# A change to a kernel

A Trainium2 kernel in raw Bass. Each change is traced through the code before it is run; then its result is given, and at the end why.

## The kernel

This version passes the check below. Parts that the changes do not touch are left out, as marked.

~~~python
import concourse.bass as bass
from concourse import mybir
from contextlib import ExitStack
def vit_tower(nc, x0, x1, x2, w0t, w1t, w2t, b012, wft, bf, idx0, idx1, idx2, w_qkv, w_out, b_out, ln_g, ln_b,
              wrt, ew1, eb1, ew2, eb2, c_ident, c_tri, c_interp1, c_interp2, c_iota, out):
    fp32, bf16, i32, u32 = mybir.dt.float32, mybir.dt.bfloat16, mybir.dt.int32, mybir.dt.uint32
    ALU, ACT, AX = mybir.AluOpType, mybir.ActivationFunctionType, mybir.AxisListType
    ds = bass.ds
    P = 128
    B, T, E = out.shape
    TT = T // P
    NT = B * TT
    GP = 16
    C0, C1, C2 = (a.shape[1] // B for a in (x0, x1, x2))
    T1, T2 = idx1.shape[0] // GP, idx2.shape[0] // GP
    EM = w0t.shape[1]
    KH = E // 2
    HD, HEADS = 16, E // 16
    U, HU = 4, HEADS // 4
    HH = HEADS // 2
    G, GU = HEADS // 4, 4
    TURN, READY = (1, 0, 3, 2), (2, 4, 4)
    NPART = 3
    QPART, KPART = (0, 1, 2, 0, 1, 0), (0, 0, 0, 1, 1, 2)
    KS = len(QPART) * HD
    KM = KS + NPART
    X0, X1, X2 = GP * C0, GP * C1, GP * C2
    QC = 2 * E // P
    STAGE = (slice(0, 2), slice(2, QC))
    RUNS = {0: ((0, 0, P), (1, 0, E - P), (1, E - P, P)), 1: ((2, 0, P),)}
    NX1, NX2 = X1 // KH, X2 // P
    G1, B2 = GP // NX1, P // T2
    assert X0 + T2 + T1 == P
    NE, _, FF = ew1.shape
    FC = FF // P
    TOPK = 2
    PAIRS = TOPK * NT
    NTILE = PAIRS + NE - 1
    SEEN = 11
    NEARLY = 15
    assert TOPK * TT * SEEN - (NE - 1) >= NEARLY and NEARLY % 3 == 0
    NREST = NTILE - NEARLY
    NLANE, BY3, SHIFT = NREST // 4, 171, 9
    assert all(n * BY3 >> SHIFT == n // 3 for n in range(P))
    SEG = P + NT * P
    RW, PR = E + 16, 16
    OFF = 2 * NT * P + P + 2 * P * PR
    EPS = 1e-5
    SCALE = 1.0 / HD ** 0.5
    slot_d = nc.dram_tensor("slot_rows", (NE * SEG + P * PR, RW), fp32).ap()
    g1_d = nc.dram_tensor("level1_patches", (idx1.shape[0], x1.shape[1]), fp32).ap()
    g2_d = nc.dram_tensor("level2_patches", (idx2.shape[0], x2.shape[1]), fp32).ap()
    o2_d = nc.dram_tensor("level2_rows", (B * T2, E), fp32).ap()
    qk_d = nc.dram_tensor("qk_parts", (2, 2, NPART, E, T), bf16).ap()
    RT, HC, NK = P // 2, FC // 2, 2 * E // P
    assert NK * RT == E and NK == 3
    NW = 3
    NTOK, FIRST = NT * P, NT * P + P
    pair_d = nc.dram_tensor("pair_rows", (2 * OFF, E), fp32).ap()
    ctx = ExitStack()
    with ctx:
        def sb(name, shape, dt=fp32):
            return ctx.enter_context(nc.sbuf_tensor(name, shape, dt))
        def ps(name, shape):
            return ctx.enter_context(nc.psum_tensor(name, shape, fp32))
        def sem(name):
            return ctx.enter_context(nc.semaphore(name))
        ident = sb("ident", [P, P])
        ident16 = sb("ident16", [P, P], bf16)
        tri = sb("tri", [P, P])
        tri16 = sb("tri16", [P, P], bf16)
        ones16 = sb("ones16", [P, P], bf16)
        ones = sb("ones", [P, P])
        mhalf = sb("mhalf", [P, TT])
        epsc = sb("epsc", [P, TT])
        warm = sb("warm", [P, 1])
        w0s = sb("w0s", [X0, EM])
        w1s = sb("w1s", [KH, NX1, EM])
        w2s = sb("w2s", [P, NX2, EM])
        wf = sb("wf", [EM, 3, E])
        bcol = sb("bcol", [EM, 3])
        brep = sb("brep", [EM, 3, P])
        bf_b = sb("bf_b", [P, E])
        wT = sb("wT", [EM, X2 + X1 + X0])
        w1f = sb("w1f", [KH, NX1, E])
        w0f = sb("w0f", [X0, E])
        hbias = sb("hbias", [P, E])
        hl = sb("hl", [P, T])
        wqkv = sb("wqkv", [KH, 2, 3 * E])
        wo = sb("wo", [KH + 1, 2, E])
        wr = sb("wr", [KH, 2, NE])
        lng_b = sb("lng_b", [P, E])
        lnb_b = sb("lnb_b", [P, E])
        i0 = sb("i0", [P, TT, GP], i32)
        i1 = sb("i1", [P, T1 * GP // P], i32)
        i2 = sb("i2", [P, T2 * GP // P], i32)
        n_shared, n_pixels = 17800, 5840
        shared = sb("shared", [P, n_shared])
        pixels = sb("pixels", [P, n_pixels])
        def carve(memory, size):
            at = [0]
            def part(shape, dt=fp32):
                n = 1
                for d in shape[1:]:
                    n *= d
                if dt == bf16:
                    n //= 2
                a = memory[0:shape[0], at[0]:at[0] + n]
                at[0] += n
                assert at[0] <= size
                if dt != fp32:
                    a = a.bitcast(dt)
                names = "abcd"[:len(shape) - 1]
                if len(shape) == 2:
                    return a
                return a.rearrange(f"p ({' '.join(names)}) -> p {' '.join(names)}",
                                   **dict(zip(names[1:], shape[2:])))
            return part
        early_pixels = carve(pixels, n_pixels)
        g2 = early_pixels([P, T2 * GP // P, B * C2])
        g1r = early_pixels([P, T1 * GP // P, B * C1])
        g0 = early_pixels([P, TT, GP, B * C0])
        g1 = carve(pixels, n_pixels)([T1, GP, B * C1])
        hrow = carve(pixels, n_pixels)([P, B, E])
        xs0 = sb("xs0", [P, TT, GP, C0])
        hr = sb("hr", [P, NT, E])
# ... lines 127 to 170 left out
        on = sb("on", [P, TT, HEADS, HD])
# ... lines 172 to 184 left out
        xr = [sb(f"xr{p}", [P, TT, TOPK, RW]) for p in range(2)]
        padt = sb("padt", [P, PR, RW])
        x2T = sb("x2T", [KH, 2 * T])
        ex = sb("ex", [P, NT, NE + TOPK])
        cum = sb("cum", [P, 2, TT, NE], bf16)
        adr = [sb(f"adr{p}", [P, TOPK, TT], i32) for p in range(2)]
        x2c = sb("x2c", [P, TT, E])
        b1r = sb("b1r", [NE, FF])
        b1t = sb("b1t", [P, FC, NTILE])
        place_i = sb("place_i", [P, NEARLY], i32)
        early_place = sb("early_place", [P, NEARLY])
        taken = sb("taken", [P, NE + 1])
        pid_i = sb("pid_i", [P, 1], i32)
        pid = sb("pid", [P, 1])
        lane_i = [sb(f"lane_i{k}", [P, 1], i32) for k in range(2)]
        lane = [sb(f"lane{k}", [P, 1]) for k in range(5)]
        place_of = sb("place_of", [P, 1])
        step4 = sb("step4", [P, TT, TOPK])
        iota = sb("iota", [P, P])
        r_gates = sb("r_gates", [P, TOPK, NT])
        r_gate = [r_gates[:, k, :] for k in range(2)]
        tot = sb("tot", [P, NE + 1])
        NB = 4
        late = carve(pixels, n_pixels)
        hT = [late([P, FF]) for p in range(2)]
        ysum = [late([P, E]) for b in range(NB)]
        xt = [late([P, RW]) for b in range(NB)]
        xtT = [late([P, NK, P]) for p in range(2)]
        r_sum = late([P, NT])
        r_tr = [late([P, 4], i32) for k in range(3)]
        r_trf = late([P, 4])
        r_ci = late([P, NE], i32)
        r_ti = late([P, NE], i32)
        r_te = [late([P, NE]) for k in range(2)]
        r_le = late([P, NE])
        r_st = late([P, NE])
        r_e = late([P, 1])
        r_s = late([P, 1])
        r_oh = late([P, NE + 1])
        r_ot = late([P, NE + 1])
        r_t = late([P, 1])
        r_d = late([P, 1])
        r_x4 = late([P, 4])
        r_tfs = late([P, NTILE])
        r_diag = late([P, 3, P])
        rowi = late([P, NTILE], i32)
        offm = late([P, NTILE])
        tab = late([P, NTILE], i32)
        r_new = late([P, NTILE], i32)
        b1e = late([NE, NTILE])
        t_dst = late([P, NTILE], i32)
        seen_c, seen_f, seen_g = (late([P, NE]) for k in range(3))
        seen_le = late([P, NEARLY, NE])
        seen_st = late([P, NEARLY, NE])
        seen_s, seen_x, seen_r = (late([P, NEARLY]) for k in range(3))
        under_q0 = carve(shared, N_QK1 + N_X2 - LIVE)
        w1h = [under_q0([P, NK, FF // 2]) for w in range(NW)]
        w2b = [under_q0([P, FC, E]) for w in range(NW)]
        b2b = [under_q0([P, E]) for w in range(NW)]
        CT, NC = 4, NT // 4
        over_q1 = carve(shared, n_shared)
        over_q1([P, N_QK1 + N_X2])
        part = [over_q1([P, CT, E]) for c in range(12)]
        part += [v[p][:, :, :, :].rearrange("p t h d -> p (t h d)").rearrange("p (t e) -> p t e", e=E) for p in range(2)]
        part += [xr[p][:, :, :, :].rearrange("p t k c -> p (t k c)")[:, 0:CT * E].rearrange("p (t e) -> p t e", e=E)
                 for p in range(2)]
        pair = [part[0:NC], part[NC:2 * NC]]
        BK = ps("BK", [P, 8, 512])
        S, ST, M0, M1 = BK[:, 0:HU, :], BK[:, HU:2 * HU, :], BK[:, 6, :], BK[:, 7, :]
        H = [[BK[:, b + c // HC, c % HC * P:(c % HC + 1) * P] for c in range(FC)] for b in (0, 6)]
        LO, HI = slice(0, RT), slice(RT, P)
        XT = BK[:, 2:4, 0:P].rearrange("p h (s t) -> p h s t", s=2)
        Y = [BK[:, 4 + h, 0:E] for h in range(2)]
        def hidden(t):
            return H[0 if t < NEARLY else (t - NEARLY + 1) % 2]
        names = ("ld_const ld_idx0 ld_idx1 ld_idx2 ga0 ga1 ga2 dve_init pool_init act_xs "
                 "pe_xT pe_h pe_x1T pe_q pe_k pe_v pe_s pe_nmT pe_st pe_pv "
                 "pe_oT pe_onT pe_yat pe_x2T pe_lg act_xT act_x1T act_q act_k act_nmT act_exp "
                 "act_oT act_onT act_x2T dve_max pool_nmp pool_nm dve_on dve_rden act_h dve_st1 dve_mv1 dve_x1 dve_q dve_k pool_q3 pool_k3 act_q2 act_k2 act_v "
                 "act_yb dve_st2 dve_mv2 dve_yn dve_st3 dve_mv3 dve_x2 dve_lg dve_pick dve_ls dve_cnt dve_pr dve_adr act_ex pe_rk act_xc dve_ln pool_vid st_id0 st_id1 pool_rs1 pool_rs2 pool_rs3 "
                 "pe_wT act_wT pe_wf act_wf dve_wf dve_g1 dve_b pe_x2T_ act_x2T_ pe_o2 dve_o2 st_o2 ld_x2 ld_o2 pe_x1T_ act_x1T_ pe_o1 act_o1 st_g2 st_g1 ld_g1 st_qA0 st_qA1 st_qB0 st_qB1 ld_qk0 ld_qk1 ld_mx0 ld_mx1 pool_var1 pool_var2 pool_var3 pool_ln pool_h2 pool_r "
                 "r_dve r_diagd pe_row pe_tot r_tab r_early "
                 "m_x0 m_x1 m_x2 m_x3 m_wa0 m_wa1 m_wa2 m_wb0 m_wb1 m_wb2 m_f0 m_f1 m_f2 m_f3 m_tr m_xT m_s1 m_gelu m_s2 m_y "
                 "m_sc0 m_sc1 m_sc2 m_sc3 ld_p0 ld_p1 ld_p2 ld_p3 ld_p4 ld_p5 ld_p6 ld_p7 c_first c_out c_gated "
                 "out_done dve_lane ld_b1 pe_b1 dve_b1 r_hot").split()
        s = {n: sem(n) for n in names}
        N_QK = 16 * (NPART + len(KPART))
        n_const = 16 * 19
        block = ctx.enter_context(nc.Block())
        LAST, DEFER = B - 1, 3
        def over_images(eng, step, low, high, first, drain=None):
            def present(i):
                return lambda d: 0 <= i + d < B
            def everywhere(d):
                return True
            for i in range(-high, first):
                step(i, i % 2, present(i))
            with eng.Fori(1, B // 2 - 2) as k:
                step(2 * k + first - 2, first % 2, everywhere)
                step(2 * k + first - 1, 1 - first % 2, everywhere)
            for i in range(first + B - 6, LAST if drain else B - low):
                step(i, i % 2, present(i))
            if drain:
                drain()
        def apart(eng):
            eng.wait_ge(s["ld_const"], n_const)
        def half(i, p):
            return (i - p) // 2
        def wait_prev(eng, which, count):
            if not (isinstance(count, int) and count <= 0):
                eng.wait_ge(which, count)
        def moe_loads(sp):
            sp.wait_ge(s["r_early"], 2)
            sp.wait_ge(s["pe_st"], U * LAST)
            def rows(t):
                at = sp.value_load(rowi[0:1, t:t + 1], min_val=0, max_val=NE * SEG + P * PR - P)
                if t == 0:
                    for p in range(2):
                        sp.wait_ge(s[f"st_id{p}"], 16 * TOPK * TT * ((SEEN + 1 - p) // 2) + 16)
                wait_prev(sp, s["m_xT"], t - NB + 1)
                sp.dma_start(xt[t % NB][:, :], slot_d[ds(at, P), :]).then_inc(s[f"m_x{t % NB}"], 16)
            def chosen(t):
                e = sp.value_load(tab[0:1, t:t + 1], min_val=0, max_val=NE - 1)
                new = sp.value_load(r_new[0:1, t:t + 1], min_val=0, max_val=1) if t >= NW else None
                return e, new
            def first(t, e, new):
                w = t % NW
                wait_prev(sp, s["m_s1"], t - NW + 1)
                for h in range(2):
                    sp.dma_start(w1h[w][h * RT:(h + 1) * RT, :, :],
                                 ew1[ds(e, 1), :, h * (FF // 2):(h + 1) * (FF // 2)].rearrange("a (k r) f -> r (a k) f", r=RT),
                                 cond=new) \
                        .then_inc(s[f"m_wa{w}"], 16)
            def second(t, e, new):
                w = t % NW
                wait_prev(sp, s["m_s2"], t - NW + 1)
                sp.dma_start(w2b[w][:, :, :], ew2[ds(e, 1), :, :].rearrange("a (c p) d -> p (a c) d", p=P),
                             cond=new) \
                    .then_inc(s[f"m_wb{w}"], 16)
                wait_prev(sp, s["m_y"], t - NW + 1)
                sp.dma_start(b2b[w][:, :], eb2[ds(e, 1), :].rearrange("a d -> (a d)").partition_broadcast(P),
                             cond=new) \
                    .then_inc(s[f"m_wb{w}"], 16)
            before = chosen(0)
            rows(0)
            rows(1)
            first(0, *before)
            for t in range(1, NTILE):
                if t == NEARLY:
                    second(t - 1, *before)
                    sp.wait_ge(s["r_tab"], 1)
                now = chosen(t)
                first(t, *now)
                if t + 1 < NEARLY:
                    rows(t + 1)
                if t != NEARLY:
                    second(t - 1, *before)
                before = now
            second(NTILE - 1, *before)
            sp.wait_ge(s["r_hot"], 2)
            counts = [sp.value_load(r_tr[2][0:1, m:m + 1], min_val=16 * (PAIRS // NB), max_val=16 * (NTILE // NB + 1))
                      for m in range(NB)]
            for m in range(NB):
                sp.wait_ge(s[f"m_sc{NB - 1 - m}"], counts[m])
            for c in range(NC):
                for k, row in ((0, 0), (1, FIRST)):
                    sp.dma_start(pair[k][c], pair_d[row:row + NTOK, :].rearrange("(p t) e -> p t e", t=NT)
                                 [:, c * CT:(c + 1) * CT, :]).then_inc(s[f"ld_p{c}"], 16)
            for c in range(NC):
                sp.wait_ge(s["c_out"], c + 1)
                sp.dma_start(out.rearrange("b (t p) e -> p (b t) e", p=P)[:, c * CT:(c + 1) * CT, :],
                             hr[:, c * CT:(c + 1) * CT, :]).then_inc(s["out_done"], 16)
            sp.wait_ge(s["out_done"], 16 * NC)
            for b in range(NB):
                sp.wait_ge(s[f"m_sc{b}"], 16 * ((NTILE - b + NB - 1) // NB))
        def early_total(pe):
            nc.tensor.matmul(M0[:, TT * (E + NE):TT * (E + NE) + NE], ones16[:, :], cum[:, SEEN % 2, 0, :], start=True, stop=True) \
                .then_inc(s["pe_tot"], 1)
        def early_b1(pe):
            pe.wait_ge(s["ld_b1"], 16)
            pe.wait_ge(s["r_early"], 3)
            for c in range(FC):
                last = nc.tensor.matmul(M0[:, c * NEARLY:(c + 1) * NEARLY], b1r[:, c * P:(c + 1) * P], b1e[:, 0:NEARLY],
                                        start=True, stop=True)
            last.then_inc(s["pe_b1"], 1)
        def total(pe):
            pe.wait_ge(s["dve_cnt"], B)
            nc.tensor.matmul(M1[:, 0:NE], ones16[:, :], cum[:, B % 2, 0, :], start=True, stop=True).then_inc(s["pe_tot"], 1)
        def table_rows(pe):
            pe.wait_ge(s["r_diagd"], 3)
            nc.tensor.matmul(M1[:, 0:3 * P], ones[:, :], r_diag[:, :, :].rearrange("p k t -> p (k t)"),
                             start=True, stop=True).then_inc(s["pe_row"], 1)
        def late_b1(pe):
            pe.wait_ge(s["r_hot"], 1)
            for c in range(FC):
                last = nc.tensor.matmul(M0[:, c * NREST:(c + 1) * NREST], b1r[:, c * P:(c + 1) * P], b1e[:, NEARLY:NTILE],
                                        start=True, stop=True)
            last.then_inc(s["pe_b1"], 1)
        def t_rows(pe, t):
            r = t % NB
            if t < NEARLY:
                pe.wait_ge(s[f"m_x{r}"], 16 * (t // NB) + 16)
            else:
                pe.wait_ge(s[f"m_f{r}"], 16 * ((t - NEARLY) // NB) + 16)
            wait_prev(pe, s["m_xT"], t)
            for f in range(2):
                for h, k in enumerate((LO, HI)):
                    last = nc.tensor.matmul(XT[:, h, f, :], xt[r][k, f * RT:f * RT + P], ident[k, k],
                                            start=True, stop=True, is_transpose=True)
            last.then_inc(s["m_tr"], 1)
        def t_up(pe, t):
            p, w = t % 2, t % NW
            pe.wait_ge(s["m_xT"], t + 1)
            pe.wait_ge(s[f"m_wa{w}"], 32 * (t // NW) + 32)
            if t == NEARLY:
                pe.wait_ge(s["dve_b1"], 2)
            wait_prev(pe, s["m_gelu"], t if t < NEARLY else t - 1)
            for c in range(HC):
                for k in range(NK):
                    for h, rows in enumerate((LO, HI)):
                        last = nc.tensor.matmul(hidden(t)[h * HC + c], w1h[w][rows, (k + h) % NK, c * P:(c + 1) * P],
                                                xtT[p][rows, k, :], start=(c == 0 and k == 0), stop=(k == NK - 1),
                                                skip_group_check=True)
            last.then_inc(s["m_s1"], 1)
        def t_down(pe, t):
            p, w = t % 2, t % NW
            pe.wait_ge(s["m_gelu"], t + 1)
            pe.wait_ge(s[f"m_wb{w}"], 32 * (t // NW) + 32)
            wait_prev(pe, s["m_y"], t)
            for c in range(FC):
                for h, rows in enumerate((LO, HI)):
                    last = nc.tensor.matmul(Y[h], hT[p][rows, c * P:(c + 1) * P], w2b[w][rows, c, :],
                                            start=(c == 0), stop=(c == FC - 1))
            last.then_inc(s["m_s2"], 1)
        def moe_tensor(pe):
            for t in range(NEARLY, NTILE):
                t_up(pe, t)
                if t + 1 < NTILE:
                    t_rows(pe, t + 1)
                t_down(pe, t - 1)
            t_down(pe, NTILE - 1)
        def t_gelu(act, t):
            p = t % 2
            if t == 0:
                act.wait_ge(s["dve_b1"], 1)
            act.wait_ge(s["m_s1"], t + 1)
            wait_prev(act, s["m_s2"], t - 1)
            for c in range(FC):
                last = nc.scalar.activation(hT[p][:, c * P:(c + 1) * P], hidden(t)[c], ACT.Gelu, bias=b1t[:, c, t:t + 1])
            last.then_inc(s["m_gelu"], 1)
        def moe_scalar(act):
            for t in range(NEARLY, NTILE):
                if t == NEARLY:
                    act.wait_ge(s["dve_b1"], 2)
                t_gelu(act, t)
                if t == NEARLY + NREST // 2:
# ... lines 441 to 445 left out
            for c in range(NC):
                act.wait_ge(s[f"ld_p{c}"], 32)
                for t in range(CT):
                    last = nc.scalar.activation(pair[1][c][:, t, :], pair[1][c][:, t, :], ACT.Copy,
                                                scale=r_gate[1][:, c * CT + t:c * CT + t + 1])
                last.then_inc(s["c_gated"], 1)
# ... lines 452 to 456 left out
        def running(dve, te):
            V = nc.vector
            c, d, sh = 0, 1, 1
            while sh < NE:
                V.tensor_copy(te[d][:, 0:sh], te[c][:, 0:sh])
                then(dve, V.tensor_tensor(te[d][:, sh:NE], te[c][:, sh:NE], te[c][:, 0:NE - sh], ALU.add))
                c, d, sh = d, c, 2 * sh
            return te[c]
        def early_counts(dve):
            dve.wait_ge(s["pe_tot"], 1)
            nc.vector.tensor_scalar(seen_c[:, :], M0[:, TT * (E + NE):TT * (E + NE) + NE], float(-P), None, ALU.add) \
                .then_inc(s["r_early"], 1)
        def early_table(dve):
# ... lines 470 to 480 left out
            V.tensor_scalar(seen_g[:, :], seen_g[:, :], float(NEARLY), 0.0, ALU.add, ALU.max)
            V.tensor_reduce(r_tfs[:, 0:NEARLY], seen_le[:, :, :], AX.X, ALU.add)
# ... lines 483 to 488 left out
            then(dve, V.tensor_scalar(seen_r[:, :], seen_x[:, :], float(P), float(P), ALU.mult, ALU.add))
            V.scalar_tensor_tensor(rowi[:, 0:NEARLY], r_tfs[:, 0:NEARLY], float(SEG), seen_r[:, :], ALU.mult, ALU.add) \
# ... lines 491 to 497 left out
        def table_ends(dve):
            V = nc.vector
            dve.wait_ge(s["pe_tot"], 2)
            V.tensor_scalar(tot[:, 0:NE], M1[:, 0:NE], float(-P), None, ALU.add)
            then(dve, V.tensor_scalar(r_ci[:, :], M1[:, 0:NE], -1.0, None, ALU.add))
            then(dve, V.tensor_scalar(r_ti[:, :], r_ci[:, :], P.bit_length() - 1, None, ALU.arith_shift_right))
            then(dve, V.tensor_tensor(r_te[0][:, :], r_ti[:, :], taken[:, 0:NE], ALU.subtract))
            running(dve, r_te)
        ends = r_te[0]
        def table_places(dve):
            V = nc.vector
            then(dve, V.tensor_scalar(r_le[:, :], ends[:, :], place_of[:, 0:1], None, ALU.is_le))
            V.tensor_tensor(r_st[:, :], r_le[:, :], ends[:, :], ALU.mult)
            then(dve, V.tensor_reduce(r_e[:, :], r_le[:, :], AX.X, ALU.add))
            V.tensor_reduce(r_s[:, :], r_st[:, :], AX.X, ALU.max)
            then(dve, V.tensor_scalar(r_oh[:, :], iota[:, 0:NE + 1], r_e[:, 0:1], None, ALU.is_equal))
            then(dve, V.tensor_tensor(r_ot[:, :], r_oh[:, :], taken[:, :], ALU.mult))
            V.tensor_tensor(r_oh[:, :], r_oh[:, :], tot[:, :], ALU.mult)
            then(dve, V.tensor_reduce(r_d[:, :], r_ot[:, :], AX.X, ALU.add))
            then(dve, V.scalar_tensor_tensor(r_x4[:, 0:1], place_of[:, :], r_s[:, 0:1], r_d[:, :], ALU.subtract, ALU.add))
            V.tensor_scalar(r_x4[:, 1:2], r_x4[:, 0:1], float(P), float(P), ALU.mult, ALU.add)
            then(dve, V.tensor_reduce(r_t[:, :], r_oh[:, :], AX.X, ALU.add))
            then(dve, V.tensor_tensor(r_t[:, :], r_t[:, :], r_x4[:, 1:2], ALU.min))
            V.tensor_tensor(r_x4[:, 2:3], r_x4[:, 1:2], r_t[:, :], ALU.subtract)
            V.scalar_tensor_tensor(r_x4[:, 3:4], r_e[:, :], float(SEG), r_t[:, :], ALU.mult, ALU.add)
            then(dve, V.tensor_scalar(r_e[:, :], r_e[:, :], float(NE - 1), None, ALU.min))
            V.tensor_scalar(r_diag[:, 0, :], ident[:, :], r_e[:, 0:1], None, ALU.mult).then_inc(s["r_diagd"], 1)
            V.tensor_scalar(r_diag[:, 1, :], ident[:, :], r_x4[:, 3:4], None, ALU.mult).then_inc(s["r_diagd"], 1)
            V.tensor_scalar(r_diag[:, 2, :], ident[:, :], r_x4[:, 2:3], None, ALU.mult).then_inc(s["r_diagd"], 1)
        def table_lists(dve):
            V = nc.vector
            dve.wait_ge(s["pe_row"], 1)
            r_tf, r_at, r_dup = (M1[:, k * P:k * P + NREST] for k in range(3))
            V.tensor_copy(rowi[:, NEARLY:NTILE], r_at)
            V.tensor_copy(r_tfs[:, NEARLY:NTILE], r_tf)
            then(dve, V.tensor_copy(tab[:, NEARLY:NTILE], r_tf))
            V.tensor_tensor(r_new[:, NEARLY:NTILE], r_tfs[:, NEARLY:NTILE], r_tfs[:, NEARLY - NW:NTILE - NW], ALU.not_equal) \
                .then_inc(s["r_tab"], 1)
            V.tensor_scalar(b1e[:, NEARLY:NTILE], r_tfs[0:NE, NEARLY:NTILE], pid[0:NE, 0:1], None, ALU.is_equal) \
                .then_inc(s["r_hot"], 1)
            V.tensor_scalar(offm[:, NEARLY:NTILE], r_dup, pid[:, 0:1], float(OFF), ALU.is_gt, ALU.mult)
        def table_bias(dve):
            dve.wait_ge(s["pe_b1"], 2)
            nc.vector.tensor_copy(b1t[:, :, NEARLY:NTILE], M0[:, 0:FC * NREST].rearrange("p (c t) -> p c t", t=NREST)) \
                .then_inc(s["dve_b1"], 1)
        def t_across(dve, t):
            V = nc.vector
            p = t % 2
            dve.wait_ge(s["m_tr"], t + 1)
            if t < NEARLY:
                V.tensor_copy(t_dst[:, t:t + 1], xt[t % NB][:, E:E + 1])
            else:
                V.tensor_tensor(t_dst[:, t:t + 1], xt[t % NB][:, E:E + 1], offm[:, t:t + 1], ALU.add)
            wait_prev(dve, s["m_s1"], t - 1)
            V.tensor_copy(xtT[p][:, 0:2, :].rearrange("p s (h t) -> p s h t", h=2),
                          XT[:, :, :, :].rearrange("p h s t -> p s h t"))
            V.tensor_copy(xtT[p][LO, 2, :].rearrange("p (h t) -> p h t", h=2), XT[HI, :, 1, :])
            V.tensor_copy(xtT[p][HI, 2, :].rearrange("p (h t) -> p h t", h=2), XT[LO, :, 0, :]) \
                .then_inc(s["m_xT"], 1)
        def t_biased(dve, t):
            V = nc.vector
            w, r = t % NW, t % NB
            dve.wait_ge(s["m_s2"], t + 1)
            wait_prev(dve, s[f"m_sc{r}"], 16 * (t // NB))
            then(dve, V.tensor_tensor(ysum[r][:, :], Y[0], b2b[w][:, :], ALU.add))
            V.tensor_tensor(ysum[r][:, :], Y[1], ysum[r][:, :], ALU.add).then_inc(s["m_y"], 1)
        def moe_vector(dve):
            V = nc.vector
            for t in range(NEARLY - 2, NTILE):
                t_biased(dve, t)
                if t + 3 < NTILE:
                    t_across(dve, t + 3)
                if t == NEARLY + 4:
                    then(dve, V.tensor_scalar(r_tr[0][:, :], iota[:, 0:NB], ends[:, NE - 1:NE], float(NEARLY), ALU.add, ALU.add))
                    then(dve, V.tensor_scalar(r_tr[1][:, :], r_tr[0][:, :], 2, None, ALU.arith_shift_right))
                    then(dve, V.tensor_copy(r_trf[:, :], r_tr[1][:, :]))
                    V.tensor_scalar(r_tr[2][:, :], r_trf[:, :], 16.0, None, ALU.mult).then_inc(s["r_hot"], 1)
                if t == NEARLY + NREST // 2 + 2:
                    dve.wait_ge(s["act_ex"], B - DEFER + 1)
                    then(dve, V.tensor_reduce(r_sum[:, :], ex[:, :, 0:NE], AX.X, ALU.add))
                if t == NEARLY + NREST // 2 + 3:
                    then(dve, V.reciprocal(r_gate[0], r_sum[:, :]))
                    V.tensor_tensor(r_gate[1], ex[:, :, NE + 1], r_gate[0], ALU.mult).then_inc(s["r_hot"], 1)
            dve.wait_ge(s["pool_r"], B)
            for c in range(NC):
                dve.wait_ge(s[f"ld_p{c}"], 32)
                for t in range(c * CT, (c + 1) * CT):
                    last = V.scalar_tensor_tensor(hr[:, t, :], pair[0][c][:, t - c * CT, :], r_gate[0][:, t:t + 1],
                                                  hr[:, t, :], ALU.mult, ALU.add)
                last.then_inc(s["c_first"], 1)
                h = hr[:, c * CT:(c + 1) * CT, :]
                dve.wait_ge(s["c_gated"], c + 1)
                dve.wait_ge(s["c_first"], c + 1)
                V.tensor_tensor(h, h, pair[1][c], ALU.add).then_inc(s["c_out"], 1)
        def t_place(pool, t):
            pool.wait_ge(s["m_y"], t + 1)
            nc.gpsimd.indirect_dma_start(pair_d, bass.IndirectOffsetOnAxis(t_dst[:, t:t + 1], 0),
                                         ysum[t % NB][:, :], None).then_inc(s[f"m_sc{t % NB}"], 16)
        def t_fetch(pool, t):
            if t == NEARLY:
                pool.wait_ge(s["r_tab"], 1)
                for p in range(2):
                    pool.wait_ge(s[f"st_id{p}"], 16 * TOPK * TT * B // 2 + 16)
            pool.wait_ge(s["m_xT"], t - NB + 1)
            at = pool.value_load(rowi[0:1, t:t + 1], min_val=0, max_val=NE * SEG + P * PR - P)
            nc.gpsimd.dma_start(xt[t % NB][:, :], slot_d[ds(at, P), :]).then_inc(s[f"m_f{t % NB}"], 16)
        def moe_gpsimd(pool):
            for t in range(NEARLY - 5, NTILE):
                if t + 5 < NTILE:
                    t_fetch(pool, t + 5)
                t_place(pool, t)
        @block.sync
        def _(sp):
            sp.dma_start(i0[:, :, :], idx0.rearrange("(c p g) -> p c g", c=TT, g=GP)).then_inc(s["ld_idx0"], 16)
            sp.dma_start(i2[:, :], idx2.rearrange("(p c) -> p c", p=P)).then_inc(s["ld_idx2"], 16)
            sp.dma_start(i1[:, :], idx1.rearrange("(p c) -> p c", p=P)).then_inc(s["ld_idx1"], 16)
            consts = [
                (ident[:, :], c_ident), (tri[:, :], c_tri), (iota[:, :], c_iota),
                (w0s[:, :], w0t),
                (w1s[:, :, :], w1t.rearrange("(c p) e -> p c e", p=KH)),
                (w2s[:, :, :], w2t.rearrange("(c p) e -> p c e", p=P)),
                *((bcol[:, l:l + 1], b012[l * EM:(l + 1) * EM, :]) for l in range(3)),
                (wf[:, :, :], wft.rearrange("(l e) n -> e l n", l=3)),
                (bf_b[:, :], bf.rearrange("a n -> (a n)").partition_broadcast(P)),
                (hl[X0:X0 + T2, :], c_interp2), (hl[X0 + T2:P, :], c_interp1),
                (wqkv[:, :, :], w_qkv.rearrange("(c p) n -> p c n", p=KH)),
                (wo[0:KH, :, :], w_out.rearrange("(c p) n -> p c n", p=KH)),
                (wo[KH:KH + 1, 1, :], b_out.rearrange("(a n) -> a n", a=1)),
                (wr[:, :, :], wrt.rearrange("(c p) n -> p c n", p=KH)),
                (lng_b[:, :], ln_g.partition_broadcast(P)),
                (lnb_b[:, :], ln_b.partition_broadcast(P)),
            ]
            for dst, src in consts:
                sp.dma_start(dst, src).then_inc(s["ld_const"], 16)
            sp.dma_start(b1r[:, :], eb1).then_inc(s["ld_b1"], 16)
            def a_mx(m, p, v):
                sp.wait_ge(s["act_nmT"], 2 * m + v + 1)
                sp.dma_start(qs[p][KS:KM, v * HH:(v + 1) * HH, :], nmT[:, v, :]).then_inc(s[f"ld_mx{v}"], 16)
            def st_qk(n, p, which):
                apart(sp)
                sp.wait_ge(s["pool_k3" if which else "pool_q3"], n + 1)
                for c, lo, hi in RUNS[which]:
                    at, w = (c * P + lo) % E, (c * P + lo) // E
                    sp.dma_start(qk_d[p, w][:, at:at + hi - lo, :].rearrange("b r t -> r b t"), qk[lo:hi, :, c, :]) \
                        .then_inc(s[f"st_q{'B' if which else 'A'}{p}"], 16)
            def ld_qk(n, p, which):
                m = half(n, p)
                wait_prev(sp, s["pe_st"], U * (n - 1))
                sp.wait_ge(s[f"st_qA{p}"], 48 * m + 48)
                if which:
                    sp.wait_ge(s[f"st_qB{p}"], 16 * m + 16)
                src = qk_d[p, which]
                if which:
                    for at, part in enumerate(KPART):
                        sp.dma_start(ks[p][at * HD:(at + 1) * HD, :, :],
                                     src[part].rearrange("(d h) t -> d h t", d=HD)).then_inc(s[f"ld_qk{p}"], 16)
                    return
                at = 0
                for nq in range(NPART, 0, -1):
                    sp.dma_start(qs[p][at * HD:(at + nq) * HD, :, :],
                                 src[0:nq].rearrange("b (d h) t -> b d h t", d=HD)).then_inc(s[f"ld_qk{p}"], 16)
                    at += nq
            def step(i, p, on):
                q = 1 - p
                if on(1):
                    st_qk(i + 1, q, 0)
                    st_qk(i + 1, q, 1)
                    ld_qk(i + 1, q, 0)
                if on(0):
                    a_mx(i, p, 0)
                if on(1):
                    ld_qk(i + 1, q, 1)
                if on(0):
                    a_mx(i, p, 1)
            rows = g2_d.rearrange("(t g) (b c) -> b t g c", g=GP, c=C2)
            def ld_x2(lo, hi):
                for b in range(lo, hi):
                    at = b % B2 * T2
                    sp.dma_start(x2r[at:at + T2, b // B2, :].rearrange("t (g c) -> t g c", c=C2), rows[b]) \
                        .then_inc(s["ld_x2"], 16)
            sp.wait_ge(s["ga2"], 16 * (T2 * GP // P))
            sp.dma_start(g2_d.rearrange("(p c) n -> p c n", p=P), g2[:, :, :]).then_inc(s["st_g2"], 16)
            sp.wait_ge(s["st_g2"], 16)
            ld_x2(0, B // 4)
            sp.wait_ge(s["ga1"], 16 * (T1 * GP // P))
            sp.dma_start(g1_d.rearrange("(p c) n -> p c n", p=P), g1r[:, :, :]).then_inc(s["st_g1"], 16)
            ld_x2(B // 4, B // 2)
            sp.wait_ge(s["st_g1"], 16)
            sp.dma_start(g1[:, :, :], g1_d.rearrange("(t g) n -> t g n", g=GP)).then_inc(s["ld_g1"], 16)
            ld_x2(B // 2, B)
            sp.wait_ge(s["dve_o2"], 1)
            sp.dma_start(o2_d.rearrange("(k q) e -> q k e", q=P), o2s[:, :, :]).then_inc(s["st_o2"], 16)
            sp.wait_ge(s["st_o2"], 16)
            sp.wait_ge(s["dve_g1"], 1)
# ... lines 692 to 1056 left out
        def _(act):
# ... lines 1058 to 1131 left out
            def f_h(n):
                act.wait_ge(s["pe_h"], n + 1)
                nc.scalar.activation(hr[:, ds(TT * n, TT), :], M0[:, 0:TT * E].rearrange("p (t e) -> p t e", e=E), ACT.Copy) \
# ... lines 1135 to 1228 left out
        def _(dve):
# ... lines 1230 to 1258 left out
            def lanes():
# ... lines 1260 to 1267 left out
                then(V.tensor_scalar(lane_i[0][:, :], pid[:, :], float(BY3), None, ALU.mult))
                then(V.tensor_scalar(lane_i[1][:, :], lane_i[0][:, :], SHIFT, None, ALU.arith_shift_right))
                then(V.tensor_copy(third[:, :], lane_i[1][:, :]))
                then(V.scalar_tensor_tensor(rest[:, :], third[:, :], -3.0, pid[:, :], ALU.mult, ALU.add))
                then(V.scalar_tensor_tensor(at[:, :], rest[:, :], float(NLANE), third[:, :], ALU.mult, ALU.add))
                V.tensor_scalar(tail[:, :], pid[:, :], float(3 * NLANE), None, ALU.is_ge)
                then(V.tensor_tensor(off[:, :], pid[:, :], at[:, :], ALU.subtract))
                then(V.scalar_tensor_tensor(place_of[:, :], off[:, :], tail[:, 0:1], at[:, :], ALU.mult, ALU.add))
            lanes()
            dve.wait_ge(s["pe_wf"], 1)
            nc.vector.tensor_tensor(hbias[:, :], BK[:, 6, E:2 * E], bf_b[:, :], ALU.add)
# ... lines 1279 to 1287 left out
            nc.vector.tensor_tensor(o2s[:, :, :], BK[:, 7, 0:2 * E].rearrange("p (k e) -> p k e", e=E),
                                    hbias[:, :].unsqueeze(1).to_broadcast([P, B // B2, E]), ALU.add) \
# ... lines 1290 to 1304 left out
            def f_hst(n):
# ... lines 1306 to 1308 left out
                norm_stats(lambda t: hr[:, ds(TT * n + t, 1), :].rearrange("p a e -> p (a e)"),
                           st1, mv1, s["dve_st1"], s["dve_mv1"], n)
            def f_x1(n):
                dve.wait_ge(s["pool_rs1"], n + 1)
                wait_prev(dve, s["pe_x1T"], n)
                normalize(lambda t: xn1[:, t, :], lambda t: hr[:, ds(TT * n + t, 1), :].rearrange("p a e -> p (a e)"),
# ... lines 1315 to 1346 left out
            def b_stats(j):
# ... lines 1348 to 1350 left out
                norm_stats(lambda t: hr[:, ds(TT * j + t, 1), :].rearrange("p a e -> p (a e)"),
                           st3, mv3, s["dve_st3"], s["dve_mv3"], j)
            def b_x2(j):
# ... lines 1354 to 1357 left out
                normalize(lambda t: x2c[:, t, :], lambda t: hr[:, ds(TT * j + t, 1), :].rearrange("p a e -> p (a e)"),
# ... lines 1359 to 1379 left out
            def b_count(j, p):
# ... lines 1381 to 1387 left out
                nc.vector.tensor_tensor(cnt[:, :, :], hot[:, 0, :, :], hot[:, 1, :, :], ALU.add).then_inc(s["dve_pick"], 1)
                dve.wait_ge(s["dve_pick"], 5 * j + 4)
                nc.vector.tensor_tensor(cum[:, p, 1, :], cum[:, p, 0, :], cnt[:, 0, :], ALU.add).then_inc(s["dve_pick"], 1)
                dve.wait_ge(s["dve_pick"], 5 * j + 5)
                nc.vector.tensor_tensor(cum[:, 1 - p, 0, :], cum[:, p, 1, :], cnt[:, 1, :], ALU.add) \
                    .then_inc(s["dve_cnt"], 1)
            def b_adr(j, p):
# ... lines 1395 to 1400 left out
                nc.vector.tensor_reduce(rks[:, :, :], prod[:, :, :, :], AX.X, ALU.add).then_inc(s["dve_adr"], 1)
                dve.wait_ge(s[f"st_id{p}"], 16 * TOPK * TT * half(j, p) + 16)
                dve.wait_ge(s["dve_adr"], 2 * j + 1)
                nc.vector.scalar_tensor_tensor(adr[p][:, :, :], ix[:, :, 0:TOPK].rearrange("p t k -> p k t"), float(SEG),
                                               rks[:, :, :], ALU.mult, ALU.add).then_inc(s["dve_adr"], 1)
# ... lines 1406 to 1449 left out
            def b_stats_own(j):
                dve.wait_ge(s["dve_ln"], 3)
                wait_prev(dve, s["pool_rs3"], j)
                norm_stats(lambda t: hr[:, TT * j + t, :], st3, mv3, s["dve_st3"], s["dve_mv3"], j)
            def ln_own(j):
                hj = hr[:, TT * j:TT * j + TT, :]
# ... lines 1456 to 1460 left out
                nc.vector.tensor_tensor(yl[:, :, :], yg[:, :, :], lnb_b[:, :].unsqueeze(1).to_broadcast([P, TT, E]),
                                        ALU.add).then_inc(s["dve_ln"], 1)
                dve.wait_ge(s["dve_ln"], 2)
                nc.vector.tensor_tensor(hj, hj, yl[:, :, :], ALU.add).then_inc(s["dve_ln"], 1)
# ... lines 1465 to 1540 left out
        def _(pool):
# ... lines 1542 to 1576 left out
            def rsqrt(rs, mv, var, ready, free, added, done, n):
                pool.wait_ge(ready, n + 1)
                wait_prev(pool, free, n)
                nc.gpsimd.tensor_tensor(var[:, :], mv[:, :, 1], epsc[:, :], ALU.add).then_inc(added, 1)
# ... lines 1581 to 1599 left out
            def ln(j):
                hj = hr[:, ds(TT * j, TT), :]
# ... lines 1602 to 1605 left out
                nc.gpsimd.tensor_tensor(yl[:, :, :], yg[:, :, :], lnb_b[:, :].unsqueeze(1).to_broadcast([P, TT, E]),
                                        ALU.add).then_inc(s["pool_ln"], 1)
                pool.wait_ge(s["pool_ln"], 2 * j + 2)
                nc.gpsimd.tensor_tensor(hj, hj, yl[:, :, :], ALU.add).then_inc(s["pool_h2"], 1)
                apart(pool)
                pool.wait_ge(s["pool_h2"], j + 1)
            def res(j):
                hj = hr[:, ds(TT * j, TT), :]
                apart(pool)
                pool.wait_ge(s["dve_x2"], j + 1)
                nc.gpsimd.tensor_tensor(hj, hj, x2c[:, :, :], ALU.add).then_inc(s["pool_r"], 1)
            def b_vid(j, p):
# ... lines 1618 to 1620 left out
                nc.gpsimd.tensor_tensor(xr[p][:, :, :, E], xr[p][:, :, :, E], step4[:, :, :], ALU.add).then_inc(s["pool_vid"], 1)
# ... lines 1622 to 1761 left out
~~~

## The check

Each version is built for the chip and then run in the instruction-level simulator with its race detector on. The run must end, and the outputs must be finite and agree with the reference within bounds. A version can fail by a data race, a semaphore race, a deadlock, NaN or inf, wrong values, a read of memory that it has not written, or a refusal by the build. The simulator fills memory that was never written with NaN and refuses most reads of bytes that still belong to an earlier tile.

## Change 1, to the kernel above

~~~diff
--- before.py
+++ after.py
@@ -40,7 +40,7 @@
     NEARLY = 15
     assert TOPK * TT * SEEN - (NE - 1) >= NEARLY and NEARLY % 3 == 0
     NREST = NTILE - NEARLY
-    NLANE, BY3, SHIFT = NREST // 4, 171, 9
+    NLANE, BY3, SHIFT = NREST // 3, 171, 9
     assert all(n * BY3 >> SHIFT == n // 3 for n in range(P))
     SEG = P + NT * P
     RW, PR = E + 16, 16
~~~

### Trace

1. The diff has one hunk. `NLANE` goes from `NREST // 4` to `NREST // 3`; `BY3`, `SHIFT` are unchanged. In the printed lines `NLANE` is read only in `lanes()`, which builds `place_of`. That feeds `r_e`, `r_x4` and `r_diag`, and through them `rowi`, `tab`, `r_new`, `b1e` and `offm` for tiles from `NEARLY`. No shape, bank or semaphore increment changes.

2. Sizes. `NK * RT == E`, `NK == 3` and `RT = 64` give E = 192. `M0[:, 0:TT*E]` fits 512 columns for TT = 2. The eight `ld_p` semaphores and the 16 entries of `part` suit NC = 8, so NT = 32, B = 16 and PAIRS = 64. NE is not printed. The SEEN assert gives 44 - (NE-1) >= 15, so NE <= 30. The `late` carve, taking FF = 768, sums to 4832 + 48*NE words of 5840, which admits NE up to 21. NE = 16 gives 5600. With NE = 16, NTILE = 79, NREST = 64, and NLANE goes 16 -> 21. With NE = 8, NTILE = 71, NREST = 56, and NLANE goes 14 -> 18.

3. Is `place_of` still a permutation? For n < 3*NLANE it is (n%3)*NLANE + n//3; from there `tail` adds `off` and gives n. NE = 16, new: n = 0,1,2 -> 0,21,42; n = 3 -> 1; n = 32 -> 52; n = 62 -> 62; n = 63 -> 63. Each place below 64 occurs once, so no real tile is lost. The 171/512 division is asserted for all n < 128. Closed.

4. Do the weight slots survive the new order? `r_new` compares `r_tfs[t]` with `r_tfs[t-NW]` after the permutation, so a skipped load is skipped only when the slot already holds that expert. The row address and the duplicate count come from the same place, and spare places clamp the expert to NE-1. These hold for any permutation.

5. Which tiles are spare? 64*128 = 8192 routed rows need between 64 and NTILE tiles, as NE experts round up. Real places in the rest are those below R = `ends[NE-1]`, and R >= 64 - 15 = 49. The old lanes cover places below 48 (NE = 16) or 42 (NE = 8), all real, and the tail is in order. Hence every real tile had an index below NEARLY + R.

6. Who depends on that order? The line `r_tr[0] = iota + ends[NE-1] + NEARLY`, shifted by 2 and multiplied by 16, becomes `counts`. Sync then does `wait_ge(m_sc{NB-1-m}, counts[m])`. With total N = R + 15 this waits for the scatters of t < N only. Then it loads `pair_d` rows 0..NTOK and FIRST..FIRST+NTOK. Sync itself awaits the scatters of t >= N only at the last lines, after `out_done`.

7. New order, NE = 16, a typical rounding total N = 72, R = 57. Spare places 57..62 sit at n = 3k+2 with k = 15..20: n = 47, 50, 53, 56, 59, 62. Real places then sit at n = 57 (19), 58 (40), 60 (20) and 61 (41), i.e. t = 72, 73, 75, 76. `counts` omits all four.

8. Does another wait order those scatters before the load? `second(78)` waits for `m_y` >= 76, i.e. `t_biased(75)`, which itself waited for slot reuse, so scatters through t = 71 have landed. Nothing in Sync's path waits for completion of t = 72, 73, 75 or 76. `m_y` shows only that `ysum` was written, not that the indirect DMA landed. The Trainium skill's DMA page says that two DMAs are not ordered without the completion semaphore. `ld_p` follows the loads, too late.

9. Do the bytes overlap? Real rows carry destinations in the lower half of `pair_d`, while spare or duplicate rows get `OFF` or pad ids, which is why unawaited spare scatters were harmless. The exact id lines are left out. Tiles 72, 73, 75 and 76 hold tokens' real rows, and the Sync load reads all of them.

10. How data-dependent is this? For NE = 16 it vanishes only when R is 62 or more, a total of 77 or more, far above the usual rounding near 72. For NE = 8, lanes reach place 53; R = 53 or more escapes and R <= 52 fails, so that case is near even. The carve size in step 2 leans to the larger NE.

11. Weighing up: the permutation and weight logic hold, but the early-release counts presume that spare tiles come last, and the wider lanes reach past the guaranteed 49 real places. The forecast is an unordered indirect write to `pair_d` against Sync's pair load, met as a data race. Stale or unwritten rows in the output would come after it.

Verdict before the run: it fails with a data race (chance of passing: 13 in 100).

### Result

The version failed with a data race.

~~~text
RaceCondition: Single-core race (core 0)
READ(pair_rows) without proper synchronization with prior op WRITE(pair_rows) that updates m_sc3 to 304, but this READ only waited on m_sc3 >= 288. Both are SDMA packets (numbered per (queue, engine) ring, over the whole run, in the order their producers registered them): prior is packet #247 on SWDGE queue 0 (qPoolDynamic) engine 0; current is packets on HWDGE queue of SP (qSPDynamicHW) engines 0,1,2,3,4,5,6,7,8,9,10,11,12,13,14,15 (#399 on engine 0): different DMA queues, and nothing but a waited semaphore orders packets across queues. Remedy: wait the earlier DMA's semaphore before issuing  [cut]
Prior Instruction I-15165 :  PL DMACopy out=[dt.float32@pair_rows_set:[[192, 24832], [1, 192]]] in=[dt.float32@pixels_set+2112:[[5840, 128], [1, 192]], dt.int32@pixels_set+5023:[[5840, 128], [1, 1]], R[Pool_last_index_15163]] queue=qPoolDynamic mode=Copy oob_is_err=True cce_op=AluOpType.bypass single_packet=False ant_dge_precooked=False  update:S[m_sc3]+=16
Current Instruction I-4872 :  SP DMACopy wait:S[m_sc0]>=R[SP_tmp_load_pixels_4859] out=[dt.float32@shared_set+8488:[[17800, 128], [1, 768]]] in=[dt.float32@pair_rows_set:[[6144, 128], [1, 768]]] queue=qSPDynamicHW mode=Copy oob_is_err=True cce_op=AluOpType.bypass single_packet=False ant_dge_precooked=True  update:S[ld_p0]+=16
~~~

## Trying a fix

Steps 6 to 8 found this fault. The prior write takes `m_sc3` to 304 = 16 * 19, so it is the scatter of t = 75; `SP` waited for `m_sc3` >= 288, 18 scatters. A repair must make the `pair_d` loads wait for every tile that the wider lanes can make real.

~~~diff
--- before.py
+++ after.py
@@ -343,8 +343,6 @@
             second(NTILE - 1, *before)
             sp.wait_ge(s["r_hot"], 2)
-            counts = [sp.value_load(r_tr[2][0:1, m:m + 1], min_val=16 * (PAIRS // NB), max_val=16 * (NTILE // NB + 1))
-                      for m in range(NB)]
-            for m in range(NB):
-                sp.wait_ge(s[f"m_sc{NB - 1 - m}"], counts[m])
+            for b in range(NB):
+                sp.wait_ge(s[f"m_sc{b}"], 16 * ((NTILE - b + NB - 1) // NB))
             for c in range(NC):
                 for k, row in ((0, 0), (1, FIRST)):
~~~

The four waits now carry the full totals that the last lines of `moe_loads` already use, so every scatter, t = 75 among them, has landed before either `pair_d` load. `NLANE` keeps its wider value. No scatter waits for those loads, so the stronger wait closes no cycle. `r_tr` is left computed but unread, and `r_hot` keeps its counts. The remaining risk is a second fault of the new order in left-out lines, which seems small. Chance of passing: 92 in 100.

The patched version passed the check.

The run confirms that full `m_sc` totals before the `pair_d` loads remove the reported race; no part was run on a chip. `NLANE` stays wider. The patch cures the fault but orders more than needed: Sync now also waits for t = 77 and 78, always spare when R is 60 or less, so the early release is given up. By the printed lines, the larger of N and NEARLY + 3 * `NLANE` - 1 = 77 would also do as the count where `r_tr` is built (not run).

## Why change 1 failed

The rule, as the message puts it, is that nothing but a waited semaphore orders packets across queues; the Trainium skill's DMA page likewise tells the author to wait on the first DMA's completion semaphore before issuing the dependent one. With `NREST // 4` = 16 the lanes permuted only places below 48, and at least 49 remaining places are real. Spare tiles therefore stayed last, and every real scatter was counted. With `NREST // 3` = 21 the lanes permute the places below 63. The spare ones among them, place 62 apart, move forward, and t = 75 gets place 20, which is always real, while `counts` still leaves out every index from N on. A chip could combine stale rows (not run).

The trace in hindsight. The forecast was right, and steps 5 to 8 decided it. The message's `pixels` offset also settles what step 2 left open: `t_dst` begins at word 4948 for NE = 16, so 5023 is t = 75.

Step 7's "typical rounding total N = 72" was a guess, as was step 10's "usual rounding near 72". The result allows any total up to 75, and t = 75 is left out for each. It gives no lower bound, because the `m_y` path of step 8 already orders Sync after 288. Step 10's escape at R >= 62 is correct.

Step 9 rested on left-out id lines. The printed write pattern names all 24832 rows of `pair_rows`, so the message alone does not show which rows overlap. The change does not touch the total, which is at most 75, so the first version left t = 75 out of `counts` too and passed. What differs is the rows that this tile carries, which bears step 9 out. The patched version leaves the lanes alone and makes Sync wait for every scatter, so it no longer depends on where spare tiles fall.

To carry over. When a change permutes work items and a later wait uses a runtime count of real ones, check that every real item still has an index below that count. A permutation that stays within the guaranteed minimum number of real items is safe in this respect; one that reaches further needs a count that covers the indices where real items can land.
